# Row mean and variance of the last normalisation, and their hand-over between ScalarE, VectorE and GpSimd in the closing pair loop

A Trainium2 kernel in raw Bass, reviewed for correctness before it was run.

## The reference

~~~python
import numpy as np
import jax
import jax.numpy as jnp
def _softmax(x, axis=-1):
    return jax.nn.softmax(x, axis=axis)
def _gelu(x):
    return jax.nn.gelu(x, approximate=True)
def _silu(x):
    return jax.nn.silu(x)
def _sigmoid(x):
    return jax.nn.sigmoid(x)
def _layernorm(x, axis=-1, eps=1e-05):
    m = jnp.mean(x, axis=axis, keepdims=True)
    v = jnp.var(x, axis=axis, keepdims=True)
    return (x - m) / jnp.sqrt(v + eps)
def _scatter_add(tgt, idx, src, axis=0):
    return tgt.at[idx].add(src)
def _segment_sum(src, seg, n):
    return jax.ops.segment_sum(src, seg, n)
kernel_name = 'mk_gnn_preln_d2_gnn_r32_379704'
def setup_inputs(seed: int=0):
    np.random.seed(seed)
    _w = jnp.asarray
    def _rec_inputs():
        import jax
        import jax.numpy as jnp
        _gk = jax.random.key(seed)
        x = -0.0006008 + 1.001 * jax.random.normal(jax.random.fold_in(_gk, 1), (3125, 256), jnp.float32)
        _s = jax.random.randint(jax.random.fold_in(_gk, 2), (25000,), 0, 3125, jnp.int32)
        _d = jax.random.randint(jax.random.fold_in(_gk, 3), (25000,), 0, 3125, jnp.int32)
        _loop = jnp.arange(3125, dtype=jnp.int32)
        src = jnp.concatenate([_s, _d, _loop])
        dst = jnp.concatenate([_d, _s, _loop])
        _o = jnp.argsort(dst, stable=True)
        src = src[_o]
        dst = dst[_o]
        edge_type_2 = jax.random.randint(jax.random.fold_in(_gk, 12), (53125,), 0, 2, jnp.int32)
        edge_weight = jax.random.uniform(jax.random.fold_in(_gk, 13), (53125,), jnp.float32, 0.0, 1)
        return (x, src, dst, edge_type_2, edge_weight)
    x, src, dst, edge_type_2, edge_weight = _rec_inputs()
    def _L0_gnn_setup():
        import jax, jax.numpy as jnp
        import numpy as np
        N_NODES = 10000
        N_EDGES = 10000
        D = 256
        D_OUT = 256
        NUM_REL = 2
        key = jax.random.key(seed)
        ks = jax.random.split(key, 16)
        s = 1.0 / np.sqrt(D)
        inp = {}
        inp['feat'] = jax.random.normal(ks[0], (N_NODES, D), dtype=jnp.float32)
        inp['src'] = jax.random.randint(ks[1], (N_EDGES,), 0, N_NODES, dtype=jnp.int32)
        inp['dst'] = jax.random.randint(ks[2], (N_EDGES,), 0, N_NODES, dtype=jnp.int32)
        inp['rel'] = jax.random.randint(ks[3], (N_EDGES,), 0, NUM_REL, dtype=jnp.int32)
        inp['W_rel'] = jax.random.normal(ks[4], (NUM_REL, D, D), dtype=jnp.float32) * s
        inp['b_rel'] = jax.random.normal(ks[5], (NUM_REL, D), dtype=jnp.float32) * s
        inp['W_ih'] = jax.random.normal(ks[6], (4 * D, D), dtype=jnp.float32) * s
        inp['b_ih'] = jax.random.normal(ks[7], (4 * D,), dtype=jnp.float32) * s
        inp['b_hh'] = jax.random.normal(ks[8], (4 * D,), dtype=jnp.float32) * s
        h = D // 2
        inp['W1'] = jax.random.normal(ks[9], (h, D), dtype=jnp.float32) * s
        inp['b1'] = jax.random.normal(ks[10], (h,), dtype=jnp.float32) * s
        inp['W2'] = jax.random.normal(ks[11], (h, h), dtype=jnp.float32) * (1.0 / np.sqrt(h))
        inp['b2'] = jax.random.normal(ks[12], (h,), dtype=jnp.float32) * (1.0 / np.sqrt(h))
        inp['W3'] = jax.random.normal(ks[13], (D_OUT, h), dtype=jnp.float32) * (1.0 / np.sqrt(h))
        inp['b3'] = jax.random.normal(ks[14], (D_OUT,), dtype=jnp.float32) * (1.0 / np.sqrt(h))
        return inp
    _L0_gnn_all = _L0_gnn_setup()
    _L0_gnn_in = {k: v for k, v in _L0_gnn_all.items() if k in ('W_rel', 'b_rel', 'W_ih', 'b_ih', 'b_hh', 'W1', 'b1', 'W2', 'b2', 'W3', 'b3')}
    del _L0_gnn_all
    def _L1_gnn_setup():
        import jax, jax.numpy as jnp
        import numpy as np
        N_NODES = 3125
        N_EDGES = 100000
        DIM_IN = 256
        DIM_OUT = 256
        key = jax.random.key(seed)
        ks = jax.random.split(key, 8)
        feat_in = jax.random.normal(ks[0], (N_NODES, DIM_IN), dtype=jnp.float32)
        edge_row = jax.random.randint(ks[1], (N_EDGES,), 0, N_NODES, dtype=jnp.int32)
        edge_col = jax.random.randint(ks[2], (N_EDGES,), 0, N_NODES, dtype=jnp.int32)
        edge_val = jax.random.uniform(ks[3], (N_EDGES,), dtype=jnp.float32)
        s1 = 1.0 / np.sqrt(DIM_IN)
        s2 = 1.0 / np.sqrt(DIM_OUT)
        W1 = jax.random.normal(ks[4], (DIM_IN, DIM_OUT), dtype=jnp.float32) * s1
        b1 = jnp.zeros((DIM_OUT,), dtype=jnp.float32)
        W2 = jax.random.normal(ks[5], (DIM_OUT, DIM_OUT), dtype=jnp.float32) * s2
        b2 = jnp.zeros((DIM_OUT,), dtype=jnp.float32)
        eps = jnp.zeros((1,), dtype=jnp.float32)
        offset = jnp.zeros((DIM_OUT,), dtype=jnp.float32)
        scale = jnp.ones((DIM_OUT,), dtype=jnp.float32)
        return {'feat_in': feat_in, 'edge_row': edge_row, 'edge_col': edge_col, 'edge_val': edge_val, 'W1': W1, 'b1': b1, 'W2': W2, 'b2': b2, 'eps': eps, 'offset': offset, 'scale': scale}
    _L1_gnn_all = _L1_gnn_setup()
    _L1_gnn_in = {k: v for k, v in _L1_gnn_all.items() if k in ('W1', 'b1', 'W2', 'b2', 'eps', 'offset', 'scale')}
    del _L1_gnn_all
    return {'x': x, 'src': src, 'dst': dst, 'edge_type_2': edge_type_2, 'edge_weight': edge_weight, 'L0_gnn_W_rel': _L0_gnn_in['W_rel'], 'L0_gnn_b_rel': _L0_gnn_in['b_rel'], 'L0_gnn_W_ih': _L0_gnn_in['W_ih'], 'L0_gnn_b_ih': _L0_gnn_in['b_ih'], 'L0_gnn_b_hh': _L0_gnn_in['b_hh'], 'L0_gnn_W1': _L0_gnn_in['W1'], 'L0_gnn_b1': _L0_gnn_in['b1'], 'L0_gnn_W2': _L0_gnn_in['W2'], 'L0_gnn_b2': _L0_gnn_in['b2'], 'L0_gnn_W3': _L0_gnn_in['W3'], 'L0_gnn_b3': _L0_gnn_in['b3'], 'L1_gnn_W1': _L1_gnn_in['W1'], 'L1_gnn_b1': _L1_gnn_in['b1'], 'L1_gnn_W2': _L1_gnn_in['W2'], 'L1_gnn_b2': _L1_gnn_in['b2'], 'L1_gnn_eps': _L1_gnn_in['eps'], 'L1_gnn_offset': _L1_gnn_in['offset'], 'L1_gnn_scale': _L1_gnn_in['scale']}
def reference(x, src, dst, edge_type_2, edge_weight, L0_gnn_W_rel, L0_gnn_b_rel, L0_gnn_W_ih, L0_gnn_b_ih, L0_gnn_b_hh, L0_gnn_W1, L0_gnn_b1, L0_gnn_W2, L0_gnn_b2, L0_gnn_W3, L0_gnn_b3, L1_gnn_W1, L1_gnn_b1, L1_gnn_W2, L1_gnn_b2, L1_gnn_eps, L1_gnn_offset, L1_gnn_scale):
    import jax
    import jax.numpy as jnp
    def _L0_gnn_ref(feat, src, dst, rel, W_rel, b_rel, W_ih, b_ih, b_hh, W1, b1, W2, b2, W3, b3):
        import jax, jax.numpy as jnp
        import numpy as np
        N_NODES = 10000
        N_EDGES = 10000
        D = 256
        D_OUT = 256
        NUM_REL = 2
        n_nodes = feat.shape[0]
        S = feat[src]
        def edge_nn(x, W, b):
            h = jax.nn.relu(x @ W.T + b)
            return jax.nn.relu(h @ W.T + b)
        msgs = jnp.zeros_like(S)
        for r in range(W_rel.shape[0]):
            msgs = jnp.where((rel == r)[:, None], edge_nn(S, W_rel[r], b_rel[r]), msgs)
        agg = jax.ops.segment_sum(msgs, dst, num_segments=n_nodes)
        gates = agg @ W_ih.T + b_ih + b_hh
        i, f, g, o = jnp.split(gates, 4, axis=-1)
        c = jax.nn.sigmoid(i) * jnp.tanh(g)
        hn = jax.nn.sigmoid(o) * jnp.tanh(c)
        x = jax.nn.relu(hn @ W1.T + b1)
        x = jax.nn.relu(x @ W2.T + b2)
        return x @ W3.T + b3
    def _L1_gnn_ref(feat_in, edge_row, edge_col, edge_val, W1, b1, W2, b2, eps, offset, scale):
        import jax, jax.numpy as jnp
        import numpy as np
        N_NODES = 3125
        N_EDGES = 100000
        DIM_IN = 256
        DIM_OUT = 256
        msg = edge_val[:, None] * feat_in[edge_col]
        aggr = jax.ops.segment_sum(msg, edge_row, num_segments=feat_in.shape[0])
        aggr = aggr + (1.0 + eps) * feat_in
        h = jnp.maximum(aggr @ W1 + b1, 0.0) @ W2 + b2
        h = jnp.maximum(h, 0.0)
        mean = jnp.mean(h, axis=1, keepdims=True)
        var = jnp.var(h, axis=1, keepdims=True) + 1e-10
        return (h - mean) * scale * jax.lax.rsqrt(var) + offset
    h = jnp.maximum(_layernorm(x, axis=-1), 0.0)
    x = x + _L0_gnn_ref(h, src, dst, edge_type_2, L0_gnn_W_rel, L0_gnn_b_rel, L0_gnn_W_ih, L0_gnn_b_ih, L0_gnn_b_hh, L0_gnn_W1, L0_gnn_b1, L0_gnn_W2, L0_gnn_b2, L0_gnn_W3, L0_gnn_b3)
    h = jnp.maximum(_layernorm(x, axis=-1), 0.0)
    x = x + _L1_gnn_ref(h, src, dst, edge_weight, L1_gnn_W1, L1_gnn_b1, L1_gnn_W2, L1_gnn_b2, L1_gnn_eps, L1_gnn_offset, L1_gnn_scale)
    return x
_drawn_inputs = setup_inputs
def setup_inputs(seed=0):
    import zlib
    import numpy as np
    out = dict(_drawn_inputs(seed))
    spreads = {'L1_gnn_b1': (0.0, 0.382),
     'L1_gnn_b2': (0.0, 0.1),
     'L1_gnn_offset': (0.0, 0.1),
     'L1_gnn_scale': (1.0, 0.2)}
    factors = {'L0_gnn_b_ih': 8.0, 'L0_gnn_b_hh': 8.0}
    for name, (base, spread) in spreads.items():
        noise = np.random.default_rng([zlib.crc32(name.encode()), seed]).standard_normal(out[name].shape)
        drawn = base * np.exp(spread * noise) if base else spread * noise
        out[name] = jnp.asarray(drawn.astype(out[name].dtype))
    for name, factor in factors.items():
        out[name] = (out[name] * factor).astype(out[name].dtype)
    return out
~~~

## The kernel before

This version passed the check below.

Parts that the change does not touch are left out, as marked.

~~~python
from contextlib import ExitStack
import concourse.bass as bass
from concourse import mybir
P = 128
F32 = mybir.dt.float32
I32 = mybir.dt.int32
BF16 = mybir.dt.bfloat16
ALU = mybir.AluOpType
ACT = mybir.ActivationFunctionType
AX = mybir.AxisListType
GROUP = 8
ACCS = 4
LAG = 3
def gnn_kernel(nc, x, src, dst, edge_type_2, edge_weight, W_rel, b_rel, W_ih, b_ih, b_hh, W1, b1, W2, b2,
               W3, b3, G_W1, G_b1, G_W2, G_b2, G_eps, G_offset, G_scale, out):
    NODES, D = x.shape
    EDGES = src.shape[0]
    NT = -(-NODES // P)
    LAST = NODES - (NT - 1) * P
    ET = -(-EDGES // P)
    NG = ET // GROUP
    NPAIR = NG // 2
    ROWS = NT * P + P
    KD = D // P
    assert D == 256 and NG * GROUP == ET and NG % 2 == 0 and ET <= 512 and NPAIR == NT + 1
    assert ROWS == 26 * P and b1.shape[0] == P
    EC = -(-ET // P)
    FULL = (EC - 1) * P
    RT = ET - FULL
    PART = EDGES - (ET - 1) * P
    ZROW = 2 * NODES
    FLAG = NG
    ctx = ExitStack()
    with ctx:
        def sb(name, shape, dt=F32):
            return ctx.enter_context(nc.sbuf_tensor(name, shape, dt))
        def sem(name):
            return ctx.enter_context(nc.semaphore(name))
        msg_table = nc.dram_tensor("msg_table", [2 * NODES + 1, D], F32).ap()
        g_table = nc.dram_tensor("g_table", [ROWS, D], F32).ap()
        acc = [nc.dram_tensor(f"acc{k}", [ROWS, D], F32).ap() for k in range(ACCS)]
# ... lines 42 to 64 left out
        NB = 22
        bias_rows = sb("bias_rows", [NB, P])
        bias = sb("bias", [P, NB])
        gate_bias = sb("gate_bias", [P, 8])
        gate_half = sb("gate_half", [P, 8])
# ... lines 70 to 73 left out
        gb1_b = sb("gb1_b", [P, D])
        scale_b = sb("scale_b", [P, D])
        offset_b = sb("offset_b", [P, D])
        eps_b = sb("eps_b", [P, 1])
# ... lines 78 to 86 left out
        loc = sb("loc", [P, NG, GROUP])
        base_f = sb("base_f", [P, NG])
        to_spare = sb("to_spare", [P, ET])
        isr = sb("isr", [P, 2, ET])
        gidx = sb("gidx", [P, ET], I32)
        dst_i = sb("dst_i", [P, ET], I32)
        ctrl = sb("ctrl", [1, NG + 8], I32)
        chk = sb("chk", [P, 8])
        chk_row = sb("chk_row", [1, 4, NG])
        bst0 = sb("bst0", [P, 6])
        mv_of = sb("mv_of", [P, 2])
        mv0 = sb("mv0", [P, NT, 2])
        veps0 = sb("veps0", [P, NT])
        mrs0 = sb("mrs0", [P, NT])
        rstd0 = sb("rstd0", [P, NT])
        nbias0 = sb("nbias0", [P, NT])
        bst = sb("bst", [P, 2, 6])
        mv = sb("mv", [P, 2, 2])
        veps = sb("veps", [P, 2])
        rstd = sb("rstd", [P, 2])
        nbias = sb("nbias", [P, 2])
        row_sum = sb("row_sum", [P, 2])
        neg_mean = sb("neg_mean", [P, 2])
        sq_sum = sb("sq_sum", [P, 2])
        hrow = sb("hrow", [P, D])
        hT = sb("hT", [P, KD, P])
        midT = sb("midT", [P, 2, KD, P])
        ysum = sb("ysum", [P, 2, D])
        yrow = sb("yrow", [P, 2, D])
        ix = sb("ix", [P, 2, GROUP], I32)
        msgs = sb("msgs", [P, 2, GROUP, D])
        oh = sb("oh", [P, 2, GROUP, P])
        tg = sb("tg", [P, 6, P])
        cell = sb("cell", [P, 2, P])
        tcell = sb("tcell", [P, 2, P])
        hn = sb("hn", [P, 2, P])
        x1T = sb("x1T", [P, P])
        x2T = sb("x2T", [P, P])
        grow = sb("grow", [P, D])
        onep = sb("onep", [P, 1])
        wloc = sb("wloc", [P, GROUP])
        scol = sb("scol", [P, 2, GROUP])
        same = sb("same", [P, 2, GROUP, P])
        ohw = oh
        ohw_first = [ih_raw[:, 0:4, :].rearrange("p c i -> p (c i)").rearrange("p (j n) -> p j n", n=P),
                     rel_raw.rearrange("p r c i -> p (r c i)").rearrange("p (j n) -> p j n", n=P)]
# ... lines 133 to 137 left out
        m_sb = sb("m_sb", [P, 2, GROUP, P])
        hwin = sb("hwin", [P, 2, D])
        comb = sb("comb", [P, 2, GROUP, D])
        b_raw, b_rest = (comb[0:3, 0, a:b, :].rearrange("p (n r) d -> p n r d", r=2) for a, b in ((0, 2), (2, 6)))
        b_acc = comb[0:3, 1, 0:6, :].rearrange("p (n r) d -> p n r d", r=2)
        def accumulator_rows(*buffers):
            flat = [b.rearrange("p a b -> p (a b)") for b in buffers]
            n = ACCS // len(flat)
            return [b[:, k * 2 * D:(k + 1) * 2 * D].rearrange("p (u d) -> p u d", u=2) for b in flat for k in range(n)]
        fa = [accumulator_rows(msgs[:, 0]), accumulator_rows(msgs[:, 1]),
              accumulator_rows(m_sb.rearrange("p b j e -> p b (j e)")),
              accumulator_rows(prior, rel_raw.rearrange("p r c i -> p (r c) i"))]
        AHEAD = len(fa)
        def pair_of(buffer, slot):
            return buffer.rearrange("p a b -> p (a b)")[:, slot * 2 * D:(slot + 1) * 2 * D].rearrange("p (u d) -> p u d", u=2)
        f_s01 = pair_of(comb[:, 0], 0)
        f_s23 = [pair_of(comb[:, 0], 1 + q) for q in range(2)]
        f_tot = [pair_of(comb[:, 1], q) for q in range(2)]
        f_rT = [pair_of(comb[:, 1], 2 + q) for q in range(2)]
        f_r = [pair_of(oh[:, 0], q) for q in range(2)]
        f_t23 = pair_of(oh[:, 1], 1)
        f_sq = pair_of(oh[:, 1], 0)
        f_q = [pair_of(same[:, 0], q) for q in range(2)]
        f_o = [pair_of(same[:, 1], q) for q in range(2)]
        bank = [ctx.enter_context(nc.psum_tensor(f"bank{i}", [P, 512], F32)) for i in range(8)]
        s_xin = [sem(f"s_xin{i}") for i in range(3)]
        s_edges = sem("s_edges"); s_wrel = sem("s_wrel"); s_bias = sem("s_bias"); s_wts = sem("s_wts")
        s_pad = sem("s_pad"); s_zero = sem("s_zero"); s_zrow = sem("s_zrow"); s_aggz = sem("s_aggz")
        s_const = sem("s_const"); s_const_step = sem("s_const_step")
        s_relps = sem("s_relps"); s_relT = sem("s_relT")
        s_ef = sem("s_ef"); s_eps_ps = sem("s_eps_ps"); s_eT = sem("s_eT")
        s_base_ps = sem("s_base_ps"); s_base = sem("s_base"); s_prep = sem("s_prep")
        s_viol = sem("s_viol"); s_ctrl = sem("s_ctrl"); s_gidx = sem("s_gidx")
        s_wps = sem("s_wps"); s_wT = sem("s_wT"); s_gb = sem("s_gb"); s_brows = sem("s_brows")
        s_stats0 = sem("s_stats0"); s_aggr0 = sem("s_aggr0"); s_veps0 = sem("s_veps0"); s_rstd0 = sem("s_rstd0")
        s_mv_of = sem("s_mv_of"); s_mrs0 = sem("s_mrs0"); s_nbias0 = sem("s_nbias0")
        s_stats = sem("s_stats"); s_aggr = sem("s_aggr"); s_veps = sem("s_veps"); s_rstd = sem("s_rstd"); s_nbias = sem("s_nbias")
        s_hrow = sem("s_hrow"); s_tr = sem("s_tr"); s_hT = sem("s_hT"); s_a = sem("s_a"); s_mid = sem("s_mid")
        s_b = sem("s_b"); s_ysum = sem("s_ysum"); s_yrow = sem("s_yrow")
        s_ystored = [sem(f"s_ystored{r}") for r in range(2)]
        s_staged = [sem(f"s_staged{b}") for b in range(2)]
        s_gathered = [[sem(f"s_gathered{b}{h}") for h in range(2)] for b in range(2)]
        s_oh = sem("s_oh"); s_summed = sem("s_summed"); s_added = sem("s_added")
        s_gates = sem("s_gates"); s_tg = sem("s_tg"); s_cell = sem("s_cell"); s_tcell = sem("s_tcell")
        s_hn = sem("s_hn"); s_w1 = sem("s_w1"); s_x1 = sem("s_x1"); s_w2 = sem("s_w2"); s_x2 = sem("s_x2")
        s_w3 = sem("s_w3"); s_xr = sem("s_xr"); s_hrow1 = sem("s_hrow1")
        s_tr1 = sem("s_tr1"); s_hT1 = sem("s_hT1"); s_g = sem("s_g"); s_grow = sem("s_grow"); s_gsc = sem("s_gsc")
        s_off = sem("s_off")
        s_gstored = [sem(f"s_gstored{n}") for n in range(2)]
        g_staged = sem("g_staged"); g_gathered = sem("g_gathered"); g_loc = sem("g_loc"); g_oh = sem("g_oh")
        g_summed = sem("g_summed"); g_added = sem("g_added")
        s_scol = sem("s_scol"); s_srow = sem("s_srow"); s_same = sem("s_same"); s_eq = sem("s_eq")
        s_ohw = sem("s_ohw"); s_prior = sem("s_prior"); s_dup = sem("s_dup"); s_dupm = sem("s_dupm")
        s_sidx = sem("s_sidx"); s_m = sem("s_m"); s_mcopied = sem("s_mcopied"); s_comb = sem("s_comb")
        s_combsb = sem("s_combsb")
        s_hwin = [sem(f"s_hwin{b}") for b in range(2)]
        s_passed = sem("s_passed")
        s_scattered = [sem(f"s_scattered{k}") for k in range(ACCS)]
        s_sstaged = [sem(f"s_sstaged{b}") for b in range(2)]
        g_staged2 = sem("g_staged2"); g_gathered2 = sem("g_gathered2")
        f_loaded = [sem(f"f_loaded{q}") for q in range(len(fa))]
        l_s23 = sem("l_s23"); l_s01 = sem("l_s01"); l_t23 = sem("l_t23"); l_mean = sem("l_mean"); l_sq = sem("l_sq"); l_tot = sem("l_tot"); l_turned = sem("l_turned")
        l_rT = sem("l_rT"); l_prod = sem("l_prod"); l_r = sem("l_r"); l_stats = sem("l_stats")
        l_aggr = sem("l_aggr"); l_veps = sem("l_veps"); l_rstd = sem("l_rstd"); l_mrs = sem("l_mrs")
        l_nbias = sem("l_nbias"); l_n = sem("l_n"); l_q = sem("l_q"); l_out = sem("l_out")
        l_stored = [sem(f"l_stored{q}") for q in range(2)]
        go_aggr = sem("go_aggr"); go_scale = sem("go_scale"); go_gather = sem("go_gather")
        go_windows = sem("go_windows"); go_stage = sem("go_stage")
        block = ctx.enter_context(nc.Block())
        NPT = (NT + 1) // 2
        assert NT == 2 * NPT - 1 and NPT % AHEAD == 1
        X_LOADS = [(0, 3), (3, 10), (10, NT - 1)]
        LEAD = X_LOADS[0][1]
        MID = 8
        N_CLEARED = 16 * (NT * ACCS + ACCS + 1)
        EARLY = NT - LAG
        G_EARLY = EARLY - 1
        assert LAG == 3
        NSLOT = 9
        def flag_of(e):
            e.wait_ge(s_ctrl, 2)
            return e.value_load(ctrl[0:1, FLAG:FLAG + 1], min_val=0, max_val=1)
        def weighted(i, b):
            return ohw_first[b] if isinstance(i, int) and i == 0 else ohw[:, b]
        @block.sync
        def _(sp):
# ... lines 224 to 241 left out
            loads = [(ih_raw[:, 0:2, :], W_ih[0:D, :].rearrange("(c p) i -> p c i", p=P)),
# ... lines 243 to 249 left out
                     (gb1_b[:, :], G_b1.unsqueeze(0).to_broadcast([P, D])),
                     (scale_b[:, :], G_scale.unsqueeze(0).to_broadcast([P, D])),
                     (offset_b[:, :], G_offset.unsqueeze(0).to_broadcast([P, D])),
                     (eps_b[:, :], G_eps.unsqueeze(0).to_broadcast([P, 1]))]
# ... lines 254 to 279 left out
            def stage_rows(i, b, fresh=False):
                sp.wait_ge(s_sidx, i * 2 + b + 1)
                sp.sem_inc(go_stage, 1)
                if not fresh:
                    sp.wait_ge(s_passed, i * (2 * GROUP) + (b * GROUP + ACCS))
# ... lines 285 to 347 left out
            def load_sums(p):
                q4, n = p % AHEAD, (1 if p == NPT - 1 else 2)
                if p >= AHEAD:
                    sp.wait_ge(l_tot, p - AHEAD + 3)
                for k in range(ACCS):
                    if p == 0:
# ... lines 354 to 356 left out
            def store_out(p, q):
                sp.wait_ge(l_out, p + 2)
                sp.dma_start(out[bass.ds(p * (2 * P), 2 * P), :].rearrange("(u p) d -> p u d", p=P), f_o[q]).then_inc(l_stored[q], 16)
            for p in range(AHEAD + 3):
                load_sums(p)
            for p in range(NPT - 1):
                store_out(p, p % 2)
                if p + AHEAD + 3 < NPT:
                    load_sums(p + AHEAD + 3)
            sp.wait_ge(l_out, NPT + 1)
            sp.dma_start(out[(NT - 1) * P:NODES, :], f_o[0][0:LAST, 0, :]).then_inc(l_stored[0], 16)
            sp.wait_ge(l_stored[0], 16 * (NPT // 2 + 1))
            sp.wait_ge(l_stored[1], 16 * (NPT // 2))
        @block.gpsimd
        def _(pool):
# ... lines 372 to 394 left out
            def scale_bias0(t):
                col = bass.ds(t, 1)
                pool.wait_ge(s_aggr0, t + 1)
                pool.tensor_tensor(veps0[:, col], mv0[:, col, 1:2].rearrange("p t a -> p (t a)"), ln_eps[:, :], ALU.add).then_inc(s_veps0, 1)
                pool.wait_ge(s_veps0, t + 1)
                pool.tensor_tensor(rstd0[:, col], veps0[:, col], minus_half[:, 0:1], ALU.pow).then_inc(s_rstd0, 1)
                pool.wait_ge(s_rstd0, t + 1)
                pool.tensor_tensor(mrs0[:, col], mv0[:, col, 0:1].rearrange("p t a -> p (t a)"), rstd0[:, col], ALU.mult).then_inc(s_mrs0, 1)
                pool.wait_ge(s_mrs0, t + 1)
                pool.tensor_tensor(nbias0[:, col], mrs0[:, col], minus_one[:, :], ALU.mult).then_inc(s_nbias0, 1)
            with pool.Fori(0, LEAD + 2) as t:
                scale_bias0(t)
# ... lines 407 to 422 left out
            def scatter_half(i, b, h):
# ... lines 424 to 426 left out
                for j in range(h * ACCS, (h + 1) * ACCS):
# ... lines 428 to 430 left out
                    pool.indirect_dma_start(acc[k], bass.IndirectOffsetOnAxis(ap=sx[:, b, j:j + 1], axis=0),
                                            comb[:, b, j, :], None, compute_op=ALU.add).then_inc(s_scattered[k], 16)
            def scatter(i, b):
                scatter_half(i, b, 0)
                scatter_half(i, b, 1)
            def root(n):
                pool.wait_ge(s_veps, n + 1)
                pool.tensor_tensor(rstd[:, 1:2], veps[:, 1:2], minus_half[:, 0:1], ALU.pow).then_inc(s_rstd, 1)
            for r in range(2):
                pool.wait_ge(s_ystored[r], 16 * NT)
# ... lines 441 to 487 left out
            def sum23(p, q4, n):
                pool.wait_ge(f_loaded[q4], (p - q4) * 16 + 16 * ACCS)
                pool.wait_ge(l_s23, p)
                pool.tensor_tensor(f_t23[:, 0:n, :], fa[q4][2][:, 0:n, :], fa[q4][3][:, 0:n, :], ALU.add).then_inc(l_t23, 1)
                pool.wait_ge(l_t23, p + 1)
                pool.wait_ge(l_tot, p + 1)
                own = aggT[:, :, bass.ds(p * (2 * P), n * P)].rearrange("p k (u n) -> p u k n", u=n)
                pool.tensor_tensor(f_s23[q4 % 2][:, 0:n, :].rearrange("p u (k n) -> p u k n", k=KD),
                                   f_t23[:, 0:n, :].rearrange("p u (k n) -> p u k n", k=KD), own, ALU.add).then_inc(l_s23, 1)
            def row_root(p, n):
                pool.wait_ge(l_veps, p + 1)
                pool.sem_inc(go_scale, 1)
                pool.wait_ge(l_out, p + 1)
                pool.tensor_tensor(rstd[:, 0:n], veps[:, 0:n], minus_half[:, 0:n], ALU.pow).then_inc(l_rstd, 1)
            sum23(0, 0, 2)
            sum23(1, 1, 2)
# ... lines 504 to 515 left out
        def _(act):
# ... lines 517 to 522 left out
            def norm_row(t):
                act.wait_ge(s_tr, t)
                act.wait_ge(s_nbias0, t + 1)
                act.activation(hrow[:, :], xr[:, bass.ds(t, 1), :].rearrange("p a d -> p (a d)"), ACT.Relu,
                               bias=nbias0[:, bass.ds(t, 1)], scale=rstd0[:, bass.ds(t, 1)]).then_inc(s_hrow, 1)
            def copy_hT(t):
                act.wait_ge(s_tr, t + 1)
# ... lines 530 to 538 left out
            def messages(t, r):
                act.wait_ge(s_ysum, t * 2 + (r + 1))
                act.wait_ge(s_ystored[r], t * 16)
                act.activation(yrow[:, r, :], ysum[:, r, :], ACT.Relu).then_inc(s_yrow, 1)
            norm_row(0)
            copy_hT(0)
# ... lines 545 to 575 left out
            def mlp1(w):
                act.wait_ge(s_w1, w + 1)
                act.wait_ge(s_w2, w)
                act.activation(x1T[:, :], bank[3][:, 2 * P:3 * P], ACT.Relu, bias=bias[:, 20:21], scale=0.5).then_inc(s_x1, 1)
            def mlp2(w):
                act.wait_ge(s_w2, w + 1)
                act.wait_ge(s_w3, w)
                act.activation(x2T[:, :], bank[3][:, 3 * P:4 * P], ACT.Relu, bias=bias[:, 21:22]).then_inc(s_x2, 1)
            def norm_row1(w):
                act.wait_ge(s_tr1, w)
                act.wait_ge(s_nbias, w + 1)
                act.activation(hrow[:, :], xr[:, bass.ds(w, 1), :].rearrange("p a d -> p (a d)"), ACT.Relu,
                               bias=nbias[:, 1:2], scale=rstd[:, 1:2]).then_inc(s_hrow1, 1)
            def copy_hT1(w):
                act.wait_ge(s_tr1, w + 1)
# ... lines 591 to 622 left out
            def copy_comb(i, b):
                copy_half(i, b, 0, 4)
                copy_half(i, b, 1, 6)
            act.sem_inc(s_combsb, 2)
            flag = flag_of(act)
            with act.If(flag < 1):
# ... lines 629 to 677 left out
                copy_m(NPAIR - 1, 1)
                copy_comb(NPAIR - 1, 1)
            with act.Else():
                with act.Fori(0, G_EARLY) as w:
                    node_tile(w, None)
                    node_tile(None, w)
                for w in range(G_EARLY, NT):
                    node_tile(w, None)
                    node_tile(None, w)
                with act.Fori(0, NPAIR) as i:
                    copy_comb(i, 0)
                    copy_comb(i, 1)
            act.nop()
            def relu_turned(p, q, n):
                act.wait_ge(l_turned, p + 1)
                act.wait_ge(l_prod, p + 1)
                act.activation(f_rT[q].rearrange("p u d -> p (u d)")[:, 0:KD * n * P], bank[q][:, 0:KD * n * P],
                               ACT.Relu).then_inc(l_rT, 1)
            def relu_rows(p, q, n):
                act.wait_ge(l_prod, p + 3)
                act.wait_ge(l_q, p)
                act.wait_ge(l_mean, p)
                for u in range(n):
                    last = act.activation(f_r[q][:, u, :], bank[2 + q][:, u * D:(u + 1) * D], ACT.Relu, accum_out=row_sum[:, u:u + 1])
                last.then_inc(l_r, 1)
            def square_rows(p, q, n):
                act.wait_ge(l_mean, p + 1)
                act.wait_ge(l_veps, p)
                act.wait_ge(l_sq, p)
                for u in range(n):
                    last = act.activation(f_sq[:, u, :], f_r[q][:, u, :], ACT.Square, bias=neg_mean[:, u:u + 1], accum_out=sq_sum[:, u:u + 1])
                last.then_inc(l_sq, 1)
            relu_turned(0, 0, 2)
            with act.Fori(0, NPT // 2 - 1) as i:
                for q in range(2):
                    relu_rows(i * 2 + q, q, 2)
                    relu_turned(i * 2 + (q + 1), 1 - q, 2)
                    square_rows(i * 2 + q, q, 2)
            relu_rows(NPT - 3, 0, 2)
            relu_turned(NPT - 2, 1, 2)
            square_rows(NPT - 3, 0, 2)
            relu_rows(NPT - 2, 1, 2)
            relu_turned(NPT - 1, 0, 1)
            square_rows(NPT - 2, 1, 2)
            relu_rows(NPT - 1, 0, 1)
            square_rows(NPT - 1, 0, 1)
        @block.vector
        def _(dve):
            def stats(v, n, which, applied, count, summed=None):
                dve.wait_ge(s_xin[0], 16)
                dve.wait_ge(applied, count)
                if summed is not None:
                    dve.wait_ge(s_xr, summed)
                dve.bn_stats(bst[:, which, :], v).then_inc(s_stats, 1)
                dve.wait_ge(s_stats, n + 1)
                dve.sem_inc(go_aggr, 1)
                dve.bn_aggr(mv[:, which, :], bst[:, which, :]).then_inc(s_aggr, 1)
                dve.wait_ge(s_aggr, n + 1)
                dve.tensor_scalar(veps[:, which:which + 1], mv[:, which, 1:2], 1e-5, None, ALU.add).then_inc(s_veps, 1)
            def x_tile(t):
                return xr[:, bass.ds(t, 1), :].rearrange("p a d -> p (a d)")
            def stats0(t):
                dve.wait_ge(s_aggr0, t)
                dve.sem_inc(go_aggr, 1)
                dve.bn_stats(bst0[:, :], x_tile(t)).then_inc(s_stats0, 1)
                dve.wait_ge(s_stats0, t + 1)
                dve.sem_inc(go_aggr, 1)
                dve.bn_aggr(mv_of[:, :], bst0[:, :]).then_inc(s_mv_of, 1)
                dve.wait_ge(s_mv_of, t + 1)
                dve.tensor_copy(mv0[:, bass.ds(t, 1), :].rearrange("p a s -> p (a s)"), mv_of[:, :]).then_inc(s_aggr0, 1)
            dve.wait_ge(s_xin[0], 16)
            dve.sem_inc(go_aggr, 1)
            for t in range(LEAD):
                stats0(t)
# ... lines 752 to 755 left out
            dve.wait_ge(s_relps, 3)
            dve.tensor_copy(bias[:, :], bank[6][:, 0:NB]).then_inc(s_relT, 1)
            dve.wait_ge(s_relT, 3)
            dve.tensor_tensor(gate_bias[:, :], bias[:, 4:12], bias[:, 12:20], ALU.add).then_inc(s_gb, 1)
            dve.wait_ge(s_gb, 1)
            dve.tensor_scalar(gate_half[:, :], gate_bias[:, :], 0.5, None, ALU.mult).then_inc(s_gb, 1)
            def edge_columns():
                for n, to in enumerate((srcT, dstT, typT)):
# ... lines 764 to 774 left out
                for r in range(2):
                    step(dve.tensor_scalar(isr[:, r, :], typT[:, :], float(r), None, ALU.is_equal))
                    step(dve.scalar_tensor_tensor(out=isr[:, r, :], in0=srcT[:, :], scalar=float(r * NODES - ZROW),
                                                  in1=isr[:, r, :], op0=ALU.add, op1=ALU.mult))
                yield
                step(dve.scalar_tensor_tensor(out=gidx[:, :], in0=isr[:, 0, :], scalar=float(ZROW), in1=isr[:, 1, :],
                                              op0=ALU.add, op1=ALU.add))
                step(dve.tensor_copy(dst_i[:, :], dstT[:, :]))
                step(dve.tensor_scalar(to_spare[:, :], srcT[:, :], -1.0, spare[:, 0:1], ALU.mult, ALU.add))
                dve.tensor_scalar(onep[:, :], eps_b[:, :], 1.0, None, ALU.add).then_inc(s_gidx, 1)
                yield
                dve.wait_ge(s_base_ps, 1)
# ... lines 787 to 790 left out
                step(dve.tensor_tensor(loc[:, :, :], dstT[:, :].rearrange("p (g j) -> p g j", j=GROUP),
                                       base_f[:, :].unsqueeze(2).to_broadcast([P, NG, GROUP]), ALU.subtract))
                step(dve.tensor_reduce(chk[:, 0:1], loc[:, :, :].rearrange("p g j -> p (g j)"), AX.X, ALU.max))
                step(dve.tensor_reduce(chk[:, 1:2], loc[:, :, :].rearrange("p g j -> p (g j)"), AX.X, ALU.min))
                step(dve.tensor_scalar(chk[:, 2:3], chk[:, 0:1], float(P - 1), None, ALU.is_gt))
                step(dve.scalar_tensor_tensor(out=chk[:, 3:4], in0=chk[:, 1:2], scalar=0.0, in1=chk[:, 2:3],
                                              op0=ALU.is_lt, op1=ALU.add))
                evacuate(2, 5)
                yield
# ... lines 800 to 802 left out
                step(dve.scalar_tensor_tensor(out=chk_row[:, 2, 0:nw], in0=wbase[0:1, 0:nw], scalar=float(P),
                                              in1=base_f[0:1, 2 * LAG:NG:2], op0=ALU.add, op1=ALU.is_gt))
                step(dve.tensor_reduce(chk_row[:, 1, 1:2], chk_row[:, 2, 0:nw], AX.X, ALU.max))
                step(dve.scalar_tensor_tensor(out=chk_row[:, 1, 1:2], in0=base_f[0:1, 4:5], scalar=float((G_EARLY - 1) * P),
# ... lines 807 to 836 left out
            def add_bias(t, r):
                dve.wait_ge(s_b, t * 2 + (r + 1))
                dve.wait_ge(s_yrow, t * 2)
                dve.tensor_tensor(ysum[:, r, :], bank[4 + r][:, 0:D], brel_b[:, r, :], ALU.add).then_inc(s_ysum, 1)
            def table_tile(t, ahead=True):
                if ahead:
# ... lines 843 to 869 left out
            def add_window(i, b):
# ... lines 871 to 873 left out
                v = aggT[:, :, bass.ds(base, P)]
                dve.tensor_tensor(v, v, bank[b][:, 0:D].rearrange("p (k n) -> p k n", k=KD), ALU.add).then_inc(s_added, 1)
            def cell_c(w):
                dve.wait_ge(s_tg, w + 1)
                dve.wait_ge(s_tcell, w)
                dve.scalar_tensor_tensor(out=cell[:, :, :], in0=tg[:, 0:2, :], scalar=1.0, in1=tg[:, 2:4, :],
                                         op0=ALU.add, op1=ALU.mult).then_inc(s_cell, 1)
            def cell_h(w):
                dve.wait_ge(s_tcell, w + 1)
                dve.wait_ge(s_w1, w)
                dve.scalar_tensor_tensor(out=hn[:, :, :], in0=tg[:, 4:6, :], scalar=1.0, in1=tcell[:, :, :],
                                         op0=ALU.add, op1=ALU.mult).then_inc(s_hn, 1)
            def residual(w):
                dve.wait_ge(s_w3, w + 1)
                dve.tensor_tensor(x_tile(w), x_tile(w), bank[4][:, 0:D], ALU.add).then_inc(s_xr, 1)
                stats(x_tile(w), w, 1, s_hrow1, w, w + 1)
            def finish_scale(v):
                dve.wait_ge(s_rstd, v + 1)
                dve.scalar_tensor_tensor(out=nbias[:, 1:2], in0=mv[:, 1, 0:1], scalar=-1.0, in1=rstd[:, 1:2],
                                         op0=ALU.mult, op1=ALU.mult).then_inc(s_nbias, 1)
            def own_part(v):
                dve.wait_ge(s_hrow1, v + 1)
                dve.tensor_tensor(x_tile(v), x_tile(v), offset_b[:, :], ALU.add).then_inc(s_off, 1)
                dve.wait_ge(s_g, v + 1)
                dve.scalar_tensor_tensor(out=aggT[:, :, bass.ds(v * P, P)], in0=bank[5][:, D:2 * D].rearrange("p (k n) -> p k n", k=KD),
                                         scalar=onep[:, 0:1], in1=gb1_b[:, :].rearrange("p (k n) -> p k n", k=KD),
                                         op0=ALU.mult, op1=ALU.add).then_inc(s_gsc, 1)
            def sources(i, b, done):
                dve.wait_ge(s_sidx, done)
# ... lines 903 to 911 left out
            def scatter_rows(i, b):
                dve.wait_ge(s_same, i * 2 + (b + 1))
                dve.wait_ge(s_dup, i * 2 + b)
                dve.tensor_tensor(prior[:, :, :], same[:, b], earlier[:, :].unsqueeze(1).to_broadcast([P, GROUP, P]),
                                  ALU.mult).then_inc(s_prior, 1)
                dve.wait_ge(s_prior, i * 2 + (b + 1))
                dve.wait_ge(s_dupm, i * 2 + b)
# ... lines 919 to 921 left out
                dve.tensor_tensor(sidx_f[:, :], dup[:, :], to_spare[:, bass.ds(i * (2 * GROUP) + b * GROUP, GROUP)],
                                  ALU.mult).then_inc(s_dupm, 1)
                dve.wait_ge(s_dupm, i * 2 + (b + 1))
                dve.tensor_tensor(sidx[:, bass.ds(i * (2 * GROUP) + b * GROUP, GROUP)], sidx_f[:, :], scol[:, b, :], ALU.add).then_inc(s_sidx, 1)
            def weigh(i, b, what, sem_in, used):
                dve.wait_ge(sem_in, i * 2 + (b + 1))
                dve.wait_ge(*used(i, b))
                wcol = wT[:, bass.ds(i * (2 * GROUP) + b * GROUP, GROUP)].unsqueeze(2).to_broadcast([P, GROUP, P])
                dve.tensor_tensor(weighted(i, b), what, wcol, ALU.mult).then_inc(s_ohw, 1)
            dve.wait_ge(s_wT, 6)
            flag = flag_of(dve)
# ... lines 933 to 1034 left out
            with dve.Else():
                with dve.Fori(0, NG) as g:
                    with dve.Fori(0, NT) as w:
                        k = g * NT + w
                        dve.wait_ge(g_oh, k)
                        dve.tensor_tensor(wloc[:, :], dstT[:, bass.ds(g * GROUP, GROUP)],
                                          wbase[:, bass.ds(w, 1)].to_broadcast([P, GROUP]), ALU.subtract).then_inc(g_loc, 1)
                        dve.wait_ge(g_loc, k + 1)
                        dve.wait_ge(g_summed, k)
                        dve.tensor_tensor(oh[:, 0, :, :], iota_row[:, :].unsqueeze(1).to_broadcast([P, GROUP, P]),
                                          wloc[:, :].unsqueeze(2).to_broadcast([P, GROUP, P]), ALU.is_equal).then_inc(g_oh, 1)
                        dve.wait_ge(g_summed, k + 1)
                        dve.wait_ge(g_added, k)
                        v = aggT[:, :, bass.ds(w * P, P)]
                        dve.tensor_tensor(v, v, bank[0][:, 0:D].rearrange("p (k n) -> p k n", k=KD), ALU.add).then_inc(g_added, 1)
                with dve.Fori(0, NT) as w:
                    cell_c(w)
                    cell_h(w)
                    residual(w)
                    finish_scale(w)
                    own_part(w)
                used = lambda i, b: (s_comb, i * 4 + (2 * b + 2))
                with dve.Fori(0, NPAIR) as i:
                    for b in range(2):
                        sources(i, b, i * 2 + b)
                        same_source(i, b, used)
                        weigh(i, b, same[:, b], s_same, used)
                        scatter_rows(i, b)
            dve.nop()
            dve.sem_inc(l_tot, 2)
            def total(p, q4, n):
                q = q4 % 2
                dve.wait_ge(f_loaded[q4], (p - q4) * 16 + 16 * ACCS)
                dve.wait_ge(l_tot, p + 2)
                dve.tensor_tensor(f_s01[:, 0:n, :], fa[q4][0][:, 0:n, :], fa[q4][1][:, 0:n, :], ALU.add).then_inc(l_s01, 1)
                dve.wait_ge(l_s01, p + 1)
                dve.wait_ge(l_s23, p + 1)
                dve.wait_ge(l_turned, p)
                dve.tensor_tensor(f_tot[q][:, 0:n, :], f_s01[:, 0:n, :], f_s23[q][:, 0:n, :], ALU.add).then_inc(l_tot, 1)
            def row_mean(p, n):
                dve.wait_ge(l_r, p + 1)
                dve.wait_ge(l_sq, p)
                dve.wait_ge(l_q, p + 1)
                dve.tensor_scalar(neg_mean[:, 0:n], row_sum[:, 0:n], -1.0 / D, None, ALU.mult).then_inc(l_mean, 1)
            def row_variance(p, n):
                dve.wait_ge(l_sq, p + 1)
                dve.wait_ge(l_rstd, p)
                dve.tensor_scalar(veps[:, 0:n], sq_sum[:, 0:n], 1.0 / D, 1e-10, ALU.mult, ALU.add).then_inc(l_veps, 1)
            def centre(p, q, n):
                dve.wait_ge(l_mean, p + 1)
                dve.wait_ge(l_out, p)
                for u in range(n):
                    last = dve.scalar_tensor_tensor(out=f_q[q][:, u, :], in0=f_r[q][:, u, :], scalar=neg_mean[:, u:u + 1], in1=scale_b[:, :],
                                                    op0=ALU.add, op1=ALU.mult)
                last.then_inc(l_q, 1)
            def add_rows(p, q, n):
                dve.wait_ge(l_rstd, p + 1)
                dve.wait_ge(l_q, p + 2)
                dve.wait_ge(l_stored[q], (p - q) * 8)
                for u in range(n):
                    last = dve.scalar_tensor_tensor(out=f_o[q][:, u, :], in0=f_q[q][:, u, :], scalar=rstd[:, u:u + 1],
                                                    in1=x_tile(p * 2 + u), op0=ALU.mult, op1=ALU.add)
                last.then_inc(l_out, 1)
            def pair_round(p, q4, n, before, after):
                q = q4 % 2
                if after:
                    total(p + 1, (q4 + 1) % AHEAD, after)
                if before:
                    add_rows(p - 1, 1 - q, 2)
                row_mean(p, n)
                centre(p, q, n)
                row_variance(p, n)
            dve.wait_ge(s_off, NT)
            dve.sem_inc(l_out, 1)
            dve.sem_inc(l_q, 1)
            total(0, 0, 2)
            pair_round(0, 0, 2, False, 2)
            with dve.Fori(0, NPT // AHEAD - 1) as i:
                for q4 in range(1, AHEAD + 1):
                    pair_round(i * AHEAD + q4, q4 % AHEAD, 2, True, 2)
            for p in range(NPT - AHEAD, NPT):
                pair_round(p, p % AHEAD, 1 if p == NPT - 1 else 2, True, (2 if p < NPT - 2 else 1) if p < NPT - 1 else 0)
            add_rows(NPT - 1, 0, 1)
        @block.tensor
        def _(pe):
            pe.wait_ge(s_const, 1)
            pe.wait_ge(s_wrel, 32)
            for r in range(2):
                for k in range(KD):
                    for c in range(KD):
                        last = pe.transpose(bank[4 + r][:, k * D + c * P:k * D + (c + 1) * P],
                                            rel_raw[:, r, c, k * P:(k + 1) * P], ident[:, :])
                last.then_inc(s_relps, 1)
# ... lines 1128 to 1435 left out
            def turn_sums(p, q, n):
                pe.wait_ge(l_tot, p + 3)
                pe.wait_ge(l_rT, p)
                for k in range(KD):
                    for u in range(n):
                        last = pe.transpose(bank[q][:, (k * n + u) * P:(k * n + u + 1) * P], f_tot[q][:, u, k * P:(k + 1) * P], ident[:, :])
                last.then_inc(l_turned, 1)
            def last_product(p, q, n):
                pe.wait_ge(l_rT, p + 1)
                pe.wait_ge(l_r, p)
                rT = f_rT[q].rearrange("p u d -> p (u d)")
                for u in range(n):
# ... lines 1448 to 1464 left out
N_WTS = 13
_INS = ['x', 'src', 'dst', 'edge_type_2', 'edge_weight', 'L0_gnn_W_rel', 'L0_gnn_b_rel', 'L0_gnn_W_ih', 'L0_gnn_b_ih',
        'L0_gnn_b_hh', 'L0_gnn_W1', 'L0_gnn_b1', 'L0_gnn_W2', 'L0_gnn_b2', 'L0_gnn_W3', 'L0_gnn_b3', 'L1_gnn_W1',
        'L1_gnn_b1', 'L1_gnn_W2', 'L1_gnn_b2', 'L1_gnn_eps', 'L1_gnn_offset', 'L1_gnn_scale']
def kernel(**inputs):
# ... lines 1470 to 1475 left out
    for name in _INS:
        a = _np.ascontiguousarray(inputs[name])
        arrays[f"in_{name}_dram"] = a
        args.append(nc.dram_tensor(f"in_{name}_dram", a.shape, _mybir.dt.from_np(a.dtype), kind="ExternalInput").ap())
    shape = inputs['x'].shape
    args.append(nc.dram_tensor("out_0_dram", shape, _mybir.dt.float32, kind="ExternalOutput").ap())
# ... lines 1482 to 1485 left out
~~~

## The change

The closing loop normalises two node tiles per trip. Row statistics move from ScalarE, which used a Relu and a Square pass with accumulator outputs, to VectorE's `bn_stats` and `bn_aggr` on the rectified rows. For the rows, ScalarE is left with one 512-column Relu per pair, and VectorE reads mean and variance straight from `mv`. The scratch tiles and semaphores of the old scheme are removed, and the variance is published before the centring so that GpSimd can take the root while VectorE centres.

~~~diff
--- before.py
+++ after.py
@@ -104,11 +104,8 @@
         mv = sb("mv", [P, 2, 2])
         veps = sb("veps", [P, 2])
         rstd = sb("rstd", [P, 2])
         nbias = sb("nbias", [P, 2])
-        row_sum = sb("row_sum", [P, 2])
-        neg_mean = sb("neg_mean", [P, 2])
-        sq_sum = sb("sq_sum", [P, 2])
         hrow = sb("hrow", [P, D])
         hT = sb("hT", [P, KD, P])
         midT = sb("midT", [P, 2, KD, P])
         ysum = sb("ysum", [P, 2, D])
@@ -155,9 +152,8 @@
         f_tot = [pair_of(comb[:, 1], q) for q in range(2)]
         f_rT = [pair_of(comb[:, 1], 2 + q) for q in range(2)]
         f_r = [pair_of(oh[:, 0], q) for q in range(2)]
         f_t23 = pair_of(oh[:, 1], 1)
-        f_sq = pair_of(oh[:, 1], 0)
         f_q = [pair_of(same[:, 0], q) for q in range(2)]
         f_o = [pair_of(same[:, 1], q) for q in range(2)]
         bank = [ctx.enter_context(nc.psum_tensor(f"bank{i}", [P, 512], F32)) for i in range(8)]
         s_xin = [sem(f"s_xin{i}") for i in range(3)]
@@ -195,12 +191,12 @@
         s_scattered = [sem(f"s_scattered{k}") for k in range(ACCS)]
         s_sstaged = [sem(f"s_sstaged{b}") for b in range(2)]
         g_staged2 = sem("g_staged2"); g_gathered2 = sem("g_gathered2")
         f_loaded = [sem(f"f_loaded{q}") for q in range(len(fa))]
-        l_s23 = sem("l_s23"); l_s01 = sem("l_s01"); l_t23 = sem("l_t23"); l_mean = sem("l_mean"); l_sq = sem("l_sq"); l_tot = sem("l_tot"); l_turned = sem("l_turned")
+        l_s23 = sem("l_s23"); l_s01 = sem("l_s01"); l_t23 = sem("l_t23"); l_tot = sem("l_tot"); l_turned = sem("l_turned")
         l_rT = sem("l_rT"); l_prod = sem("l_prod"); l_r = sem("l_r"); l_stats = sem("l_stats")
-        l_aggr = sem("l_aggr"); l_veps = sem("l_veps"); l_rstd = sem("l_rstd"); l_mrs = sem("l_mrs")
-        l_nbias = sem("l_nbias"); l_n = sem("l_n"); l_q = sem("l_q"); l_out = sem("l_out")
+        l_aggr = sem("l_aggr"); l_veps = sem("l_veps"); l_rstd = sem("l_rstd")
+        l_q = sem("l_q"); l_out = sem("l_out")
         l_stored = [sem(f"l_stored{q}") for q in range(2)]
         go_aggr = sem("go_aggr"); go_scale = sem("go_scale"); go_gather = sem("go_gather")
         go_windows = sem("go_windows"); go_stage = sem("go_stage")
         block = ctx.enter_context(nc.Block())
@@ -695,33 +691,19 @@
                                ACT.Relu).then_inc(l_rT, 1)
             def relu_rows(p, q, n):
                 act.wait_ge(l_prod, p + 3)
                 act.wait_ge(l_q, p)
-                act.wait_ge(l_mean, p)
-                for u in range(n):
-                    last = act.activation(f_r[q][:, u, :], bank[2 + q][:, u * D:(u + 1) * D], ACT.Relu, accum_out=row_sum[:, u:u + 1])
-                last.then_inc(l_r, 1)
-            def square_rows(p, q, n):
-                act.wait_ge(l_mean, p + 1)
-                act.wait_ge(l_veps, p)
-                act.wait_ge(l_sq, p)
-                for u in range(n):
-                    last = act.activation(f_sq[:, u, :], f_r[q][:, u, :], ACT.Square, bias=neg_mean[:, u:u + 1], accum_out=sq_sum[:, u:u + 1])
-                last.then_inc(l_sq, 1)
+                act.activation(f_r[q][:, 0:n, :].rearrange("p u d -> p (u d)"), bank[2 + q][:, 0:n * D], ACT.Relu).then_inc(l_r, 1)
             relu_turned(0, 0, 2)
             with act.Fori(0, NPT // 2 - 1) as i:
                 for q in range(2):
                     relu_rows(i * 2 + q, q, 2)
                     relu_turned(i * 2 + (q + 1), 1 - q, 2)
-                    square_rows(i * 2 + q, q, 2)
             relu_rows(NPT - 3, 0, 2)
             relu_turned(NPT - 2, 1, 2)
-            square_rows(NPT - 3, 0, 2)
             relu_rows(NPT - 2, 1, 2)
             relu_turned(NPT - 1, 0, 1)
-            square_rows(NPT - 2, 1, 2)
             relu_rows(NPT - 1, 0, 1)
-            square_rows(NPT - 1, 0, 1)
         @block.vector
         def _(dve):
             def stats(v, n, which, applied, count, summed=None):
                 dve.wait_ge(s_xin[0], 16)
@@ -1070,23 +1052,30 @@
                 dve.wait_ge(l_s01, p + 1)
                 dve.wait_ge(l_s23, p + 1)
                 dve.wait_ge(l_turned, p)
                 dve.tensor_tensor(f_tot[q][:, 0:n, :], f_s01[:, 0:n, :], f_s23[q][:, 0:n, :], ALU.add).then_inc(l_tot, 1)
-            def row_mean(p, n):
+            def row_stats(p, q, n):
                 dve.wait_ge(l_r, p + 1)
-                dve.wait_ge(l_sq, p)
+                dve.wait_ge(l_aggr, p)
+                for u in range(n):
+                    last = dve.bn_stats(bst[:, u, :], f_r[q][:, u, :])
+                last.then_inc(l_stats, 1)
+                dve.wait_ge(l_stats, p + 1)
                 dve.wait_ge(l_q, p + 1)
-                dve.tensor_scalar(neg_mean[:, 0:n], row_sum[:, 0:n], -1.0 / D, None, ALU.mult).then_inc(l_mean, 1)
-            def row_variance(p, n):
-                dve.wait_ge(l_sq, p + 1)
+                dve.sem_inc(go_aggr, 1)
+                for u in range(n):
+                    last = dve.bn_aggr(mv[:, u, :], bst[:, u, :])
+                last.then_inc(l_aggr, 1)
+                dve.wait_ge(l_aggr, p + 1)
                 dve.wait_ge(l_rstd, p)
-                dve.tensor_scalar(veps[:, 0:n], sq_sum[:, 0:n], 1.0 / D, 1e-10, ALU.mult, ALU.add).then_inc(l_veps, 1)
+                dve.sem_inc(go_aggr, 1)
+                dve.tensor_scalar(veps[:, 0:n], mv[:, 0:n, 1:2].rearrange("p t a -> p (t a)"), 1e-10, None, ALU.add).then_inc(l_veps, 1)
             def centre(p, q, n):
-                dve.wait_ge(l_mean, p + 1)
+                dve.wait_ge(l_aggr, p + 1)
                 dve.wait_ge(l_out, p)
                 for u in range(n):
-                    last = dve.scalar_tensor_tensor(out=f_q[q][:, u, :], in0=f_r[q][:, u, :], scalar=neg_mean[:, u:u + 1], in1=scale_b[:, :],
-                                                    op0=ALU.add, op1=ALU.mult)
+                    last = dve.scalar_tensor_tensor(out=f_q[q][:, u, :], in0=f_r[q][:, u, :], scalar=mv[:, u, 0:1], in1=scale_b[:, :],
+                                                    op0=ALU.subtract, op1=ALU.mult)
                 last.then_inc(l_q, 1)
             def add_rows(p, q, n):
                 dve.wait_ge(l_rstd, p + 1)
                 dve.wait_ge(l_q, p + 2)
@@ -1100,11 +1089,10 @@
                 if after:
                     total(p + 1, (q4 + 1) % AHEAD, after)
                 if before:
                     add_rows(p - 1, 1 - q, 2)
-                row_mean(p, n)
+                row_stats(p, q, n)
                 centre(p, q, n)
-                row_variance(p, n)
             dve.wait_ge(s_off, NT)
             dve.sem_inc(l_out, 1)
             dve.sem_inc(l_q, 1)
             total(0, 0, 2)
~~~

## The check

The check is the build for the chip, then a run in the instruction-level simulator with its race detector on. The run must end, and the outputs must be finite and agree with the reference within bounds. The ways it can end:

A. it passes
B. a data race: two accesses to the same memory (SBUF, PSUM or DRAM) that nothing orders, a PSUM bank conflict among them
C. a semaphore race: a wait that different increments can meet, or an increment or clear that is not ordered with a wait and can change what the wait sees
D. deadlock or hang: instructions wait on each other for ever, whether the build finds the cycle, the simulator stops, or the run times out
E. NaN or inf turns up in an output or on the way
F. wrong values: finite, but they differ from the reference by more than the check allows
G. a read of memory that was never written or still holds another tile's data, or an access out of bounds
H. the build refuses the kernel: no space, an operand or instruction that the hardware rules do not allow, or a check of the builder such as low-precision accumulation
I. the chip stops the program with an error

## The review, before the run

NPT is 13, so p runs 0..12, with n=2 except n=1 at p=12. `l_q` and `l_out` each start at 1 through `sem_inc`.

**`f_r[q]`, written by ScalarE, read by VectorE.** Its readers are now `bn_stats(p)` and `centre(p)`. `relu_rows(p)` overwrites what trip p-2 read and waits `l_q >= p`. After `centre(p-2)`, `l_q` is 1+(p-1)=p. `bn_stats(p-2)` is earlier on the same engine and was itself waited for through `l_stats`. The dropped `l_mean` wait only guarded `row_sum`. Safe.

**`bank[2+q]`.** The single activation reads `0:n*D`, at most 512 fp32, which is exactly one bank. It still waits `l_prod >= p+3` and increments `l_r` once per pair, so the PE wait `l_r >= p` keeps its meaning.

**`bst`.** `bn_stats(p)` overwrites what `bn_aggr(p-1)` read, and `dve.wait_ge(l_aggr, p)` covers that. `bn_aggr(p)` waits `l_stats >= p+1`. Only the last of two instructions increments, the pattern `centre` and `add_rows` already used.

**`mv`.** It is single-buffered and has two readers per trip: the `veps` add and `centre`. `bn_aggr(p)` waits `l_q >= p+1`, which means `centre(p-1)` is done. The `veps` add of p-1 precedes that `centre` on VectorE. Both readers of trip p wait `l_aggr >= p+1`.

**Overlap with the earlier phase.** `stats(..., 1, ...)` also uses `bst[:, 1]`, `mv[:, 1]` and `veps[:, 1]`. Their last readers are `bn_aggr`, `finish_scale` and GpSimd's `root`. `own_part` waits `s_hrow1`, which follows `s_nbias` and `s_rstd`. The closing phase starts with `dve.wait_ge(s_off, NT)`, so all are finished.

**`veps` and `rstd`.** The `veps` write waits `l_rstd >= p`, so `row_root(p-1)` has read the old value. `row_root(p)` waits `l_veps >= p+1` and `l_out >= p+1`; the second means `add_rows(p-1)` has used the old `rstd`.

**`f_q`.** `centre(p)` waits `l_out >= p`, which is `add_rows(p-2)`. `add_rows(p)` waits `l_q >= p+2`, which is `centre(p)`.

**Deadlock.** Round p on VectorE is `total(p+1)`, `add_rows(p-1)`, `row_stats(p)`, `centre(p)`. The new waits on `l_stats`, `l_aggr` and `l_q` are met by earlier VectorE work. `l_rstd >= p` was already demanded by `add_rows(p-1)` in the same round. That root needs `l_veps >= p` from the previous round and `l_out >= p` from `add_rows(p-2)`. Publishing `l_veps` before `centre` only helps. On ScalarE, `relu_rows(p)` needs `centre(p-2)`, which does not depend on it. ScalarE covers p=0..9 in its loop, then 10, 11 and 12. No cycle.

**Semaphores.** `l_stats` and `l_aggr` existed with no visible user and now have one producer and one waiter. `go_aggr` is never waited on in the shown code. No visible line still uses a removed name.

**Numerics.** `(f_r - mean) * scale` has the right sign with `ALU.subtract`. `bn_aggr` gives population variance, as the layer-norm path already assumes, and 1e-10 is added. A constant row gives zero variance and a finite root. The row width of 256 matches existing `bn_stats` calls.

**Least trust.** `mv[:, 0:n, 1:2].rearrange("p t a -> p (t a)")` merges a stride-2 dimension of count 2 with a dimension of count 1. The existing `mv0[:, col, 1:2]` merge has count 1 in both. There the outer step, 2, also differs from the inner extent, so the view code must already tolerate single-element dimensions. Dropping the trailing one leaves a legal `[P, 2]` operand at step 2. A builder that tolerated only outer single-element dimensions would refuse it. The merge in `f_r[q][:, 0:n, :]` is contiguous.

Chances: A 90%, B 2%, C 1%, D 1%, E 0.5%, F 1%, G 0.5%, H 3.5%, I 0.5%.
Forecast: A.

## The result

The version passed the check.

## Which parts matter

Each of these was run through the same check:

- the change without its part at lines 199 to 202 (from `l_s23 = sem("l_s23"); l_s01 = sem("l_s01"); l_t23 = sem("l_t23"); l_me`) of the kernel before: passed the check

## Why

Every value that the old two-pass scheme carried through `row_sum`, `neg_mean` and `sq_sum` now passes through `bst` and `mv`. Each reuse of those two tiles has a wait in front of it. With 3125 nodes NT is 25 and NPT is 13, so p runs 0 to 12. `l_q` and `l_out` each start at 1.

**Statistics read after they are written.** `bn_aggr(p)` follows `dve.wait_ge(l_stats, p + 1)`. The variance add and `centre(p)` both follow `dve.wait_ge(l_aggr, p + 1)`. These are same-engine hand-overs, and the Trainium skill page on VectorE's perf modes reports stale reads there when nothing waits. Dropping either wait would be the easy slip. Not run.

**`bst` and `mv`, one copy each for all pairs.** `bn_stats(p)` waits `l_aggr >= p`, so `bn_aggr(p-1)` has read `bst`. `bn_aggr(p)` waits `l_q >= p + 1`. After `centre(p-1)` that semaphore is 1 + p, so the old mean has been used. The variance add of p-1 is proved done by the `l_rstd >= p` wait of `add_rows(p-1)`, because `row_root(p-1)` waits for `l_veps >= p`. `add_rows(p-1)`, earlier in the same round, also asks for `l_q >= p + 1`, so the `l_q` wait of `row_stats(p)` repeats a demand already met. Leaving it out was not run.

**`f_r[q]`, two copies.** `relu_rows(p)` overwrites what trip p-2 read. It waits `l_q >= p`, the value after `centre(p-2)`, and the `bn_stats` of that trip was waited for earlier on VectorE. The deleted `l_mean` wait protected only `row_sum`, which no longer exists.

**`veps` and `rstd`.** The add into `veps` waits `l_rstd >= p`, so GpSimd's `row_root(p-1)` has read the previous value. `row_root(p)` waits `l_veps >= p + 1` and `l_out >= p + 1`. The second means that `add_rows(p-1)` has used the old `rstd`.

**No cycle.** In round p VectorE meets `add_rows(p-1)` first and the `l_rstd >= p` wait of `row_stats(p)` after it. `add_rows(p-1)` already asks for `l_rstd >= p`, so the later wait adds no demand. Had it been `p + 1`, VectorE would wait, ahead of the `veps` write, for `row_root(p)`, which waits for that very write. Not run.

**Trip counts.** ScalarE runs p = 0 to 9 in its loop of five double trips, then 10, 11 and 12. VectorE runs 0, then 1 to 8, then 9 to 12. `l_r` still rises once per pair, so the PE's `pe.wait_ge(l_r, p)` means what it did.

**Numbers.** The old tile held the negated mean and used `ALU.add`. `mv[:, u, 0:1]` holds the mean itself and the operator became `ALU.subtract`. Changing only one of the two would have centred on the wrong side. Not run.

**Build.** The merged view `mv[:, 0:n, 1:2].rearrange("p t a -> p (t a)")` was accepted with n = 2 and with n = 1.

The one run with a part left out kept the old semaphore declarations and passed. Removing them is therefore clean-up and not part of what makes the change correct. That run says nothing about the waits inside `row_stats`; no run left one of them out. The remaining GpSimd calls and part of the PE's closing code are left out above, so their order is taken from the pass.

## On a chip

The pass rests on the simulator, and no chip run is shown. The skill page on PSUM says that two engines in one bank and quadrant at once raise an error and return wrong data, so ScalarE's 512-column read of `bank[2 + q]` depends on `l_prod` and `l_r` holding the PE off in real timing. Whether the change saves time is shown by nothing here.

## The review in hindsight

The forecast was right. A central step was the treatment of `mv` as a single-buffered tile with two readers: it showed that `l_q >= p+1` means `centre(p-1)` is done, and that the variance add is issued before that `centre`. Issue order alone does not prove that add complete; together with the `l_q >= p+1` wait on the later `centre(p-1)` it does, and the `l_rstd >= p` wait in `add_rows(p-1)`, which the review did not name there, proves it too. The deadlock paragraph also held, because it found the same `l_rstd >= p` demand already made by `add_rows(p-1)` earlier in the round.

The place of least trust, the merge of a stride-2 dimension with a trailing one of count 1, was a fair suspicion. It was argued from the existing `mv0` view rather than from the builder, and the build settled it.

One loose phrase: "one waiter" holds for `l_aggr` if it means one waiting engine. Three lines wait on it, two in `row_stats` and one in `centre`, all on VectorE. It does not touch the conclusion.

## What to carry to other kernels

When statistics move from one engine to another, list each small tile that carries them and write down, for trip p, the semaphore value that proves its last reader is done, starting offsets included. Before accepting a deleted wait, name the buffer it protected and check that the buffer is gone or covered by another wait. Between two VectorE instructions, look for a semaphore wait even when issue order seems enough, since the skill page on VectorE measures stale reads without one.
